# A change to a kernel

A Trainium2 kernel in raw Bass. Each change is traced through the code before it is run; then its result is given, and at the end why.

## The inputs

The reference program's inputs, by name, type and shape:

~~~text
x: float32 [64, 32, 256]
ctx_1024: float32 [64, 257, 256]
mask_BxS2_bf1: bool [64, 257]
L0_xattn_ln_x_g: float32 [256]
L0_xattn_ln_x_b: float32 [256]
L0_xattn_ln_l_g: float32 [256]
L0_xattn_ln_l_b: float32 [256]
L0_xattn_qn_g: float32 [64]
L0_xattn_kn_g: float32 [64]
L0_xattn_Wq: float32 [256, 1024]
L0_xattn_Wkv: float32 [256, 2048]
L0_xattn_Wout: float32 [1024, 256]
L0_xattn_bout: float32 [256]
L0_attn_Wq: float32 [256, 256]
L0_attn_Wk: float32 [256, 256]
L0_attn_Wv: float32 [256, 256]
L0_attn_Wo: float32 [256, 256]
L0_attn_qn_w: float32 [16]
L0_attn_kn_w: float32 [16]
L0_ffn_gate_w: float32 [256, 64]
L0_ffn_shared_gate_w: float32 [256, 1]
L0_ffn_shared_gate_up_w: float32 [256, 1024]
L0_ffn_shared_down_w: float32 [512, 256]
L0_ffn_expert_gate_up_w: float32 [64, 256, 256]
L0_ffn_expert_down_w: float32 [64, 128, 256]
L1_xattn_wq: float32 [256, 16, 64]
L1_xattn_wk: float32 [256, 16, 64]
L1_xattn_wv: float32 [256, 16, 64]
L1_xattn_wo: float32 [16, 64, 256]
L1_xattn_bo: float32 [256]
L1_attn_c_attn_w: float32 [768, 256]
L1_attn_c_attn_b: float32 [768]
L1_attn_q2l_w: float32 [32, 16]
L1_attn_q2l_b: float32 [32]
L1_attn_kv2l_w: float32 [32, 16]
L1_attn_kv2l_b: float32 [32]
L1_attn_l2o_w: float32 [16, 32]
L1_attn_l2o_b: float32 [16]
L1_attn_wqk_w: float32 [32, 32]
L1_attn_wqk_b: float32 [32]
L1_attn_cproj_w: float32 [256, 256]
L1_attn_cproj_b: float32 [256]
L1_ffn_weight: float32 [256, 256]
L1_ffn_aux_weight1: float32 [256, 256]
L1_ffn_aux_weight2: float32 [256, 256]
L1_ffn_bias: float32 [256]
~~~

## The kernel

This version passes the check below. Parts that the changes do not touch are left out, as marked.

~~~python
from collections import namedtuple
from contextlib import ExitStack, contextmanager
import numpy as np
import concourse.bass as bass
from concourse import mybir
F32 = mybir.dt.float32
BF16 = mybir.dt.bfloat16
U32 = mybir.dt.uint32
F32R = mybir.dt.float32r
U8 = mybir.dt.uint8
ALU = mybir.AluOpType
ACT = mybir.ActivationFunctionType
AX = mybir.AxisListType
P = 128
B, S, D = 64, 32, 256
NT = B * S // P
BT = P // S
FC = D // P
H, DH = 16, 64
INNER = H * DH
NP_ = INNER // P
CTX = 257
KF = 2
LEFT = CTX - KF * P
GB = 8
NG = B // GB
GT = GB * S
HC = H // BT
# ... lines 29 to 32 left out
PARTS = 3
# ... lines 34 to 36 left out
class Kit:
    def __init__(self, nc, ctx, dram):
        self.nc, self.dram, self.used = nc, dram, []
        self.all = ctx.enter_context(nc.psum_tensor("banks", [P, 8, 512], F32))
        self.bank = [self.all[:, 2 * i:2 * i + 2, :] for i in range(4)]
        self.X = ctx.enter_context(nc.sbuf_tensor("residual", [P, NT, D], F32))
        self.ident = ctx.enter_context(nc.sbuf_tensor("ident", [P, P], F32))
        self.ident16 = ctx.enter_context(nc.sbuf_tensor("ident16", [P, P], BF16))
# ... lines 45 to 56 left out
    def psum(self, i):
        return self.bank[i // 2][:, i % 2, :]
# ... lines 59 to 72 left out
def row_stats(nc, dve, rows, stats, mean_var, stats_done, aggr_done, base=0):
# ... lines 74 to 82 left out
class Norm:
    def __init__(self, kit, stage, stack):
        self.kit, self.nc = kit, kit.nc
# ... lines 86 to 95 left out
    def root(self, pool, first, count, calls):
        pool.wait_ge(self.s.kept, first + count)
        part = slice(first, first + count)
# ... lines 99 to 101 left out
    def rows(self, out, n, rstd=None):
# ... lines 103 to 115 left out
def past(engine, sem, value):
    if not isinstance(value, int) or value > 0:
        engine.wait_ge(sem, value)
class KeyedFront:
    RB, QB, KEYS = 4, 4, 4
    ROWS = KF * P
    TAIL = S + LEFT
    NK = ROWS + TAIL
    def __init__(self, kit, stack, stage, weights):
        self.kit, self.weights = kit, weights
        ROWS, NK = self.ROWS, self.NK
        self.m = kit.buffers(
            stack, q=([P, self.QB, NP_, S], F32), kT=([P, 2, NP_, NK], F32), mask=([P, 2, NK], BF16), one=([P, P], BF16), tails=([P, 2, D], F32R),
            raw=([P, 2, KF, D], F32), stats=([P, KF, 6], F32), mv=([P, 2, KF, 2], F32), rstd=([P, 2, KF], F32), rows=([P, self.RB, KF, D], F32),
# ... lines 130 to 136 left out
    def raw(self, engine, n, j):
# ... lines 138 to 145 left out
        for at, rows in ((0, d.lat_hi_b[n]), (S, d.lat_lo_b[n]), (2 * S, d.lat_hi_b[n]), (PARTS * S, d.last_parts[n])):
            engine.dma_start(self.m.tails[at:at + rows.shape[0], j % 2, :].bitcast(F32), rows).then_inc(self.stack_in[j % 2], 16)
def keyed_vector(front, dve):
    kit, nc, m, s, wk = front.kit, front.kit.nc, front.m, front.s, front.weights.mk
    RB, KEYS, ROWS, NK = front.RB, front.KEYS, front.ROWS, front.NK
# ... lines 151 to 176 left out
    def keys(n, k, i, banks=key_bank):
# ... lines 178 to 187 left out
def keyed_pool(front, pool):
    kit, nc, m, s, wk = front.kit, front.kit.nc, front.m, front.s, front.weights.mk
    RB, KEYS, ROWS, NK = front.RB, front.KEYS, front.ROWS, front.NK
# ... lines 191 to 206 left out
def keyed_scalar(front, act):
    kit, nc, m, s, wk = front.kit, front.kit.nc, front.m, front.s, front.weights.mk
    RB, KEYS, ROWS, NK = front.RB, front.KEYS, front.ROWS, front.NK
# ... lines 210 to 233 left out
def keyed_tensor(front, pe):
    kit, nc, m, s, wk = front.kit, front.kit.nc, front.m, front.s, front.weights.mk
    RB, KEYS, ROWS, NK = front.RB, front.KEYS, front.ROWS, front.NK
    rows_bank, norm_bank, key_bank, raw_in = front.rows_bank, front.norm_bank, front.key_bank, front.raw_in
    def rows_T(n, b):
        pe.wait_ge(s.rows, (n + 1) * KF)
        past(pe, s.x_lo, n)
        if not isinstance(n, int) or n >= 3:
            pe.wait_ge(s.mix1, n + (-3))
        for f in range(FC):
            for t in range(KF):
                mm = nc.tensor.transpose(rows_bank[:, f * ROWS + t * P:f * ROWS + (t + 1) * P], m.rows[:, b, t, f * P:(f + 1) * P], kit.ident[:])
        mm.then_inc(s.rT_ps, 1)
    def keys(n, k, i, banks=key_bank):
# ... lines 248 to 293 left out
    return named(dict(rows_T=rows_T, keys=keys, key_sums=key_sums, sums_T=sums_T, norms_T=norms_T, spread=spread))
def latent_queries(kit, cross, front, ahead):
    nc, d = kit.nc, kit.dram
    X = kit.X
    XP = 4
# ... lines 299 to 302 left out
    with kit.stage() as st:
        m = kit.buffers(
# ... lines 305 to 309 left out
            qT=([P, 2, BT, NP_, S], F32), kT=([P, 2, BT, NP_, S], F32), last=([B, D], F32), mvl=([B, 1, 2], F32), rl=([B, 1], F32),
# ... lines 311 to 313 left out
        s = kit.sems("lat", "w_in wk_in last_in valid_in half set ident16 stats aggr eps r1 r1sq var2 r2 r gain cent ln_ready hi lo lnT_ps lnT k_ps k_sq k_copied kss "
                     "q_ps q_sq q_copied qss rq_scaled rq rk_scaled rk qh kh qT_ps qT_low qT_high kT_ps kT last_cent passed lastn last_hi last3 lastT_ps lastT kl_ps kl_sq "
                     "kl_copied kl_ss rkl_scaled rkl klh klT_ps klT masked mask_out last_out sel_in high split")
        x_in = kit.several("lat", "x_in", XP)
        ln_stored, qT_stored, kT_stored = kit.pair("lat", "ln_stored"), kit.pair("lat", "qT_stored"), kit.pair("lat", "kT_stored")
        def past(engine, sem, value):
            if not isinstance(value, int) or value > 0:
                engine.wait_ge(sem, value)
        with nc.Block(no_gpsimd_drain=True) as block:
            @block.sync
            def _(sp):
                x_tiles = d.x.rearrange("(t p) d -> p t d", p=P)
                def rows(i):
                    part = slice(i * NT // XP, (i + 1) * NT // XP)
# ... lines 328 to 376 left out
            def _(dve):
# ... lines 378 to 387 left out
                def variances(tiles, count):
                    part = slice(tiles.start, tiles.stop)
# ... lines 390 to 393 left out
                def roots(tiles, count):
                    part = slice(tiles.start, tiles.stop)
# ... lines 396 to 521 left out
            def _(pool):
# ... lines 523 to 527 left out
                def first_roots(tiles, calls):
                    part = slice(tiles.start, tiles.stop)
                    hold(pool, s.aggr, tiles.stop, s.passed)
                    inv_root(nc, pool, kit.neg_half[:, 0:len(tiles)], m.r1[:, part], m.mv[:, part, 1], 1.0, LN_EPS, ALU.add, s.eps, calls + 1, s.r1)
                def second_roots(tiles, calls, count):
                    part = slice(tiles.start, tiles.stop)
# ... lines 534 to 583 left out
            def _(act):
                f = keyed_scalar(front, act)
                def rows_T(n, k):
                    act.wait_ge(s.lnT_ps, n + 1)
                    nc.scalar.copy(m.lnT[:, k].rearrange("p f t -> p (f t)"), kit.psum(0)[:, 0:FC * P]).then_inc(s.lnT, 1)
# ... lines 589 to 610 left out
                def keys_T(n, k, stores):
                    act.wait_ge(kT_stored[k], stores * 16)
                    for i, bank in enumerate((1, 6)):
                        act.wait_ge(s.kT_ps, n * 2 + (i + 1))
                        nc.scalar.copy(m.kT[:, k, :, i * HP:(i + 1) * HP, :], kit.psum(bank).rearrange("p (a b t) -> p b a t", a=HP, b=BT)).then_inc(s.kT, 1)
# ... lines 616 to 673 left out
            def _(pe):
# ... lines 675 to 677 left out
                def rows_T(n, k):
                    pe.wait_ge(s.ln_ready, n + 1)
                    past(pe, s.lnT, n)
                    for f in range(FC):
                        mm = nc.tensor.transpose(kit.psum(0)[:, f * P:(f + 1) * P], m.ln[:, k, f * P:(f + 1) * P], kit.ident[:])
                    mm.then_inc(s.lnT_ps, 1)
                def product(lhsT, rows, bank, w, done):
                    for half in range(2):
                        for f in range(FC):
                            mm = nc.tensor.matmul(kit.psum(bank + half)[0:rows, :], lhsT[:, f, :], w[:, f, half * 512:(half + 1) * 512], start=(f == 0), stop=(f == FC - 1))
                    mm.then_inc(done, 1)
# ... lines 689 to 705 left out
                def keys_T(n, k):
                    pe.wait_ge(s.kh, n + 1)
                    columns(m.key[:, k, 0:HP * P], 1, P, s.kT_ps)
                    pe.wait_ge(s.qT_low, n + 1)
                    columns(m.key[:, k, HP * P:INNER], 6, P, s.kT_ps)
# ... lines 711 to 779 left out
class CrossWeights:
    def __init__(self, kit, stack, stage, keyed):
        self.kit, self.keyed = kit, keyed
        self.m = kit.buffers(stack, wv=([P, FC, INNER], F32), wo=([P, NP_, D], F32), bo=([P, D], F32))
        if keyed:
            self.mk = kit.buffers(stack, wk_hi=([P, FC, INNER], F32R), wk_lo=([P, FC, INNER], F32R), sel=([P, 2, P], BF16),
                                  g_x=([P, D], F32), b_x=([P, D], F32), heads=([P, 2, S], F32))
            self.loaded, self.count = kit.semaphore(f"{stage}_loaded"), 16 * 6
        else:
            self.mp = kit.buffers(stack, wkT=([P, NP_, D], F32))
            self.first, self.first_count = kit.semaphore(f"{stage}_first"), 16 * 2
            self.loaded, self.count = kit.semaphore(f"{stage}_loaded"), 16 * 2
# ... lines 792 to 806 left out
def cross_keyed(kit, stage, weights, front, plain, after):
    nc, d = kit.nc, kit.dram
    X, wm, wk = kit.X, weights.m, weights.mk
    RB, QB, KEYS, ROWS, TAIL, NK = front.RB, front.QB, front.KEYS, front.ROWS, front.TAIL, front.NK
# ... lines 811 to 814 left out
    with kit.stage() as st:
        own = kit.buffers(
            st, oT=([P, NP_, GT], F32), mix=([P, FC, H, GT], F32), r_hi=([P, 2, KF, D], F32R), r_lo=([P, 2, KF, D], F32R),
            score=([P, HC, NK], F32), top=([P, HC], F32), ntop=([P, HC], F32), mass=([P, HC], F32), rmass=([P, HC], F32),
# ... lines 819 to 822 left out
        score, prob_bank, mix_bank = [kit.psum(i) for i in range(HC)], [kit.psum(i) for i in range(KF + 1)], [kit.psum(3), kit.psum(4)]
        out_bank = [kit.psum(4), kit.psum(5)]
        def place(h):
            return BT * (2 * (h // 8) + h % 2) + h // 2 % BT
# ... lines 827 to 832 left out
        with nc.Block(no_gpsimd_drain=True) as block:
# ... lines 834 to 855 left out
            def _(dve):
# ... lines 857 to 873 left out
                def probs_low(n):
# ... lines 875 to 877 left out
                    part = slice(2 * S, PARTS * S + LEFT)
# ... lines 879 to 961 left out
            def _(act):
# ... lines 963 to 974 left out
                def mixed(n, j):
# ... lines 976 to 1008 left out
            def _(pe):
                f = keyed_tensor(front, pe)
                def scores(n, k, j, loads):
# ... lines 1012 to 1036 left out
                def mix(n, k, f, loads):
                    part = slice(f * P, (f + 1) * P)
                    if f == 0:
                        pe.wait_ge(s.r_lo, n + 1)
                        pe.wait_ge(stack_in[k], loads * 64)
                    terms = [(r[:, k, t, part], p[:, t, :], done, n * KF + (t + 1)) for t, r, p, done in (
                        (0, m.r_hi, m.p_hi, s.p_hi), (0, m.r_lo, m.p_hi, None), (1, m.r_hi, m.p_hi, s.p_hi), (1, m.r_lo, m.p_hi, None),
                        (0, m.r_hi, m.p_lo, s.p_lo), (1, m.r_hi, m.p_lo, s.p_lo))]
                    terms.append((m.tails[:, k, part], m.p_tail[:], s.t_lo, n + 1))
                    for at, (lhsT, rhs, done, count) in enumerate(terms):
                        if f == 0 and done is not None:
                            pe.wait_ge(done, count)
                        mm = nc.tensor.matmul(mix_bank[f], lhsT, rhs, start=(at == 0), stop=(at == len(terms) - 1))
                    mm.then_inc(s.mix_ps, 1)
                def project(g, more):
# ... lines 1052 to 1055 left out
                    for i in range(NP_ // 2):
                        if i >= 2:
                            pe.wait_ge(s.o_dve if i % 2 else s.o_act, g * (NP_ // 4) + i // 2)
                        for pr in (2 * i, 2 * i + 1):
                            for half in range(2):
                                h = 2 * pr + half
                                for f in range(FC):
                                    mm = nc.tensor.matmul(key_bank[i % 2][half * DH:(half + 1) * DH, (pr % 2) * GT:(pr % 2 + 1) * GT],
                                                          wm.wv[:, f, h * DH:(h + 1) * DH], m.mix[:, f, place(h), :], start=(f == 0), stop=(f == FC - 1),
                                                          skip_group_check=True)
# ... lines 1066 to 1103 left out
def cross_plain(kit, stage, kept, weights, w_q, norm, turning, after):
    nc, d = kit.nc, kit.dram
    X, wm, wkT = kit.X, weights.m, weights.mp.wkT
    RB, TB = 4, 4
    HALF = HC // 2
    GN = GT // P
    with kit.stage() as st:
        with ExitStack() as before:
            rotary = RotaryProducts(kit, before, turning)
        m = kit.buffers(
            st, mix=([P, FC, H, GT], F32), qT=([P, NP_, GT], F32), qk=([P, FC, GB, H, S], F32),
# ... lines 1115 to 1125 left out
        score, spread = kit.bank[0:2], kit.bank[2]
# ... lines 1127 to 1133 left out
        def past(engine, sem, value):
            if value > 0:
                engine.wait_ge(sem, value)
# ... lines 1137 to 1141 left out
        with nc.Block(no_gpsimd_drain=True) as block:
# ... lines 1143 to 1162 left out
            def _(dve):
# ... lines 1164 to 1190 left out
                def normed(n, h):
                    k, part = n % 2, slice(h * HALF, (h + 1) * HALF)
# ... lines 1193 to 1327 left out
            def _(act):
                def rows_T(u, tiles):
                    act.wait_ge(s.xlT_ps, u + 1)
                    nc.scalar.copy(m.xlT[:, :, span(tiles)], kit.psum(6).rearrange("p (f t) -> p f t", f=FC)[:, :, span(tiles)]).then_inc(s.xlT, 1)
# ... lines 1332 to 1347 left out
                def mixed(n, j):
# ... lines 1349 to 1395 left out
            def _(pe):
                def rows_T(g, tiles, n):
                    pe.wait_ge(s.xl, g * GN + tiles.stop)
                    past(pe, s.mix0, n)
                    if g == 0:
                        past(pe, s.q_act, 2 * tiles.start)
                    for f in range(FC):
                        for i in tiles:
                            mm = nc.tensor.transpose(kit.psum(6)[:, f * GT + i * P:f * GT + (i + 1) * P], m.xl[:, i, f * P:(f + 1) * P], kit.ident[:])
                    mm.then_inc(s.xlT_ps, 1)
# ... lines 1406 to 1417 left out
                def scores(n, h):
                    j = n % GB
                    if h == 0:
                        pe.wait_ge(rowsT_in[n % TB], uses(n, TB) * 16)
                    for c in range(h * HALF, (h + 1) * HALF):
                        past(pe, s.p, (n - 1) * HC + c + 1)
                        for f in range(FC):
                            mm = nc.tensor.matmul(score[h][:, c - h * HALF, 0:CTX], m.qk[:, f, j, c * BT:(c + 1) * BT, :].rearrange("p h q -> p (h q)"),
                                                  m.rowsT[:, n % TB, f, :], start=(f == 0), stop=(f == FC - 1))
                        mm.then_inc(s.s_ps, 1)
# ... lines 1428 to 1435 left out
                def mix(n):
                    k = n % 2
                    pe.wait_ge(s.r_lo, n + 1)
                    past(pe, s.mix0, n)
                    past(pe, s.mix1, n)
                    for f in range(FC):
                        part = slice(f * P, (f + 1) * P)
                        terms = [(w[:, k, t, part], p[:, t, :], done, n * KF + (t + 1)) for t, w, p, done in (
                            (0, m.r_hi, m.p_hi, s.p_hi), (0, m.r_lo, m.p_hi, None), (1, m.r_hi, m.p_hi, s.p_hi), (1, m.r_lo, m.p_hi, None),
                            (0, m.r_hi, m.p_lo, s.p_lo), (1, m.r_hi, m.p_lo, s.p_lo))]
                        for at, (lhsT, rhs, done, count) in enumerate(terms):
                            if f == 0 and done is not None:
                                pe.wait_ge(done, count)
                            mm = nc.tensor.matmul(kit.bank[3][:, f, :], lhsT, rhs, start=(at == 0), stop=(at == len(terms) - 1))
                        mm.then_inc(s.mix_ps, 1)
# ... lines 1451 to 1470 left out
                def project(g):
                    pe.wait_ge(s.mix0, (g + 1) * GB)
                    pe.wait_ge(s.mix1, (g + 1) * GB)
                    for i in range(NP_ // 2):
                        if i >= 2:
                            pe.wait_ge(s.o_dve if i % 2 else s.o_act, g * (NP_ // 4) + i // 2)
                        for pr in (2 * i, 2 * i + 1):
                            for half in range(2):
                                h = 2 * pr + half
                                for f in range(FC):
                                    mm = nc.tensor.matmul(spread[half * DH:(half + 1) * DH, i % 2, (pr % 2) * GT:(pr % 2 + 1) * GT],
                                                          wm.wv[:, f, h * DH:(h + 1) * DH], m.mix[:, f, h, :], start=(f == 0), stop=(f == FC - 1),
                                                          skip_group_check=True)
# ... lines 1484 to 1533 left out
class PlainWeights:
    rotary = False
    def __init__(self, kit, stack):
        self.kit = kit
        self.m = kit.buffers(stack, w=([P, FC, 3 * D], F32), wo=([P, FC, D], F32), gain=([P, 2], F32))
        self.zeroed, self.loaded, self.count = kit.semaphore("plain_zeroed"), kit.semaphore("plain_loaded"), 16 * (4 + 2 * BT)
# ... lines 1540 to 1549 left out
class RotaryWeights:
    rotary = True
    def __init__(self, kit, stack):
        self.kit = kit
# ... lines 1554 to 1556 left out
        self.zeroed, self.loaded, self.count = kit.semaphore("rotary_zeroed"), kit.semaphore("rotary_loaded"), 16 * (5 + 8)
# ... lines 1558 to 1571 left out
        self.kit, self.out = kit, weights
# ... lines 1573 to 1588 left out
        nc, kit, m, s, w = self.kit.nc, self.kit, self.m, self.s, self.out.m.w
# ... lines 1590 to 1601 left out
        nc, kit, s, w = self.kit.nc, self.kit, self.s, self.out.m.w
# ... lines 1603 to 1607 left out
        nc, kit, m, s = self.kit.nc, self.kit, self.m, self.s
# ... lines 1609 to 1638 left out
        nc, kit, m, s = self.kit.nc, self.kit, self.m, self.s
# ... lines 1640 to 1661 left out
def self_attention(kit, stage, weights, norm, ahead, extra, after):
    nc = kit.nc
    X = kit.X
    rotary, wm = weights.rotary, weights.m
    LS = S ** -0.5
    EV = D // H
    VB = 5
    QK = 1024 if rotary else 512
    GN = GT // P
    with kit.stage() as st:
        m = kit.buffers(
            st, xl=([P, 2, D], F32), xlT=([P, 2, FC, P], F32), qk=([P, 2, 2 * H, S], F32), v=([P, VB, H, S], F32), qT=([P, 2, HC, P], F32), kT=([P, 2, HC, P], F32),
            score=([P, H, S], F32), top=([P, H], F32), prob=([P, H, S], F32), mass=([P, H], F32), rmass=([P, H], F32), pT=([P, 2, H, S], F32), yT=([P, FC, P], F32))
        if rotary:
            r = kit.buffers(st, one=([P, P], BF16), causal=([P, HC, S], BF16),
                            lat=([P, 2 * H, S], F32), turn=([P, 2 * H, S], F32), qrT=([P, 512], F32), qb=([P, 1], F32))
# ... lines 1678 to 1684 left out
        score = kit.all[:, 4:8, 0:P].rearrange("p a (c k) -> p a c k", c=HC)
        mixed = kit.all[:, 4:8, P:P + FC * S].rearrange("p b (f q) -> p b f q", f=FC)
        def place(h):
            return h % BT * HC + h // BT
        def past(engine, sem, value):
            if value > 0:
                engine.wait_ge(sem, value)
# ... lines 1692 to 1694 left out
        with nc.Block(no_gpsimd_drain=True) as block:
# ... lines 1696 to 1699 left out
            def _(dve):
# ... lines 1701 to 1708 left out
                def cosines(n):
                    past(dve, s.kT_ps, n - 1)
                    for done, i in ((0, 1), (1, 0)):
                        dve.wait_ge(s.qk_ps, n * 2 + i + 1)
                        if done:
                            dve.wait_ge(s.lat, n * 2 + 1)
                        nc.vector.tensor_tensor(m.qk[:, n % 2, i * H:(i + 1) * H, :].rearrange("p h (i e) -> p h i e", e=2),
                                                kit.psum(2 + i).rearrange("p (h i e) -> p h i e", h=H, e=2),
                                                wm.cos[:].unsqueeze(1).unsqueeze(3).to_broadcast([P, H, 16, 2]), ALU.mult).then_inc(s.cosed, 1)
                def queries_keys(n):
                    if rotary:
                        dve.wait_ge(s.cosed, n * 2 + 2)
                        dve.wait_ge(s.turned, n * 2 + 2)
                        nc.vector.tensor_tensor(m.qk[:, n % 2], m.qk[:, n % 2], r.turn[:], ALU.add).then_inc(s.qk, 1)
                    else:
                        if n < 2:
                            dve.wait_ge(s.zero, (first_qk, all_qk)[n])
                        dve.wait_ge(s.raw, n + 1)
                        dve.wait_ge(s.rss, n + 1)
                        past(dve, s.kT_ps, n - 1)
                        nc.vector.tensor_tensor(m.qk[:, n % 2, :, 0:16], r.raw[:, n % 2].rearrange("p (h e) -> p h e", e=16),
                                                r.rss[:, n % 2].unsqueeze(2).to_broadcast([P, 2 * H, 16]), ALU.mult).then_inc(s.qk, 1)
                def shifted(n):
                    dve.wait_ge(s.s_ps, n + 1)
                    nc.vector.tensor_reduce(m.top[:].rearrange("p (a c) -> p a c", a=BT), score, AX.X, ALU.max).then_inc(s.top, 1)
                    dve.wait_ge(s.top, n + 1)
                    past(dve, s.p, n)
                    nc.vector.tensor_tensor(m.score[:].rearrange("p (a c) k -> p a c k", a=BT), score,
                                            m.top[:].rearrange("p (a c) -> p a c", a=BT).unsqueeze(3).to_broadcast([P, BT, HC, S]), ALU.subtract).then_inc(s.shift, 1)
                def softmax(n):
# ... lines 1739 to 1745 left out
                    past(dve, s.y_ps, n - 1)
                    nc.vector.transpose(m.pT[:, n % 2].rearrange("p h q -> p (h q)"), m.prob[:].rearrange("p h k -> p (h k)")).then_inc(s.pT, 1)
# ... lines 1748 to 1754 left out
                def step(n, has):
                    if n == -4:
                        constants()
                    if has(1):
                        shifted(n + 1)
                    if has(-1):
                        add(n - 1)
                    if has(1):
                        softmax(n + 1)
                    if has(6):
# ... lines 1765 to 1767 left out
                    if has(3):
                        queries_keys(n + 3)
                    if has(4):
# ... lines 1771 to 1777 left out
                def constants():
                    dve.wait_ge(weights.loaded, weights.count)
                    if rotary:
                        nc.vector.tensor_scalar(r.qb[:], wm.wqkb[:], LS, None, ALU.mult).then_inc(s.qb, 1)
                        nc.vector.tensor_copy(r.causal[:], wm.causal[:].unsqueeze(1).to_broadcast([P, HC, S])).then_inc(s.masked, 1)
# ... lines 1783 to 1786 left out
            def _(pool):
                def inner(n):
                    if rotary:
                        pool.wait_ge(s.lat, n * 2 + 2)
                        past(pool, s.qk, n)
                        lat, turn = (x[:].rearrange("p h (i e) -> p h i e", e=2) for x in (r.lat, r.turn))
                        for e in range(2):
                            nc.gpsimd.tensor_tensor(turn[:, :, :, e], lat[:, :, :, 1 - e], wm.sin[:, e, :].unsqueeze(1).to_broadcast([P, 2 * H, 16]), ALU.mult).then_inc(s.turned, 1)
                    else:
                        pool.wait_ge(s.ss, n + 1)
                        past(pool, s.qk, n - 1)
# ... lines 1798 to 1801 left out
                def step(n, has):
                    if rotary and has(2):
                        bias(n + 2)
                    if has(4):
# ... lines 1806 to 1808 left out
                    if has(-2) and n % GN == 1:
# ... lines 1810 to 1815 left out
                if not rotary:
                    nc.gpsimd.memset(m.qk[:, 0], 0.0).then_inc(s.zero, 1)
                nc.gpsimd.memset(m.v[:, 1:VB], 0.0).then_inc(s.zero, 1)
                if not rotary:
                    nc.gpsimd.memset(m.qk[:, 1], 0.0).then_inc(s.zero, 1)
                steps(step)
            @block.scalar
            def _(act):
                def rows_T(n):
                    act.wait_ge(s.xlT_ps, n + 1)
                    past(act, s.qk_ps, (n - 1) * (2 if rotary else 1))
                    nc.scalar.copy(m.xlT[:, n % 2].rearrange("p f t -> p (f t)"), kit.psum(0)[:, 0:D]).then_inc(s.xlT, 1)
                def inner(n):
                    if rotary:
                        past(act, s.turned, n * 2)
                        for i in range(2):
                            act.wait_ge(s.qk_ps, n * 2 + i + 1)
                            if i == 1:
                                act.wait_ge(s.cosed, n * 2 + 1)
                            nc.scalar.copy(r.lat[:, i * H:(i + 1) * H, :], kit.psum(2 + i).rearrange("p (h l) -> p h l", h=H)).then_inc(s.lat, 1)
                    else:
                        act.wait_ge(s.qk_ps, n + 1)
                        past(act, s.ss, n)
                        nc.scalar.activation(r.sq[:], kit.psum(2), ACT.Square).then_inc(s.sq, 1)
                        past(act, s.qk, n - 1)
                        nc.scalar.copy(r.raw[:, n % 2], kit.psum(2)).then_inc(s.raw, 1)
                def values(n):
                    act.wait_ge(s.v_ps, n + 1)
                    if n < 2:
                        act.wait_ge(s.zero, (first_v, all_v)[n])
                    past(act, s.y_ps, n - VB + 1)
                    src = kit.psum(1)[:, D:2 * D].rearrange("p (a i e) -> p a i e", i=2, e=EV)
                    dst = m.v[:, n % VB].rearrange("p (a i) l -> p a i l", i=2)
                    for i in range(2):
                        nc.scalar.copy(dst[:, :, i, i * EV:(i + 1) * EV], src[:, :, i, :]).then_inc(s.v, 1)
                def queries_T(n):
                    act.wait_ge(s.qT_ps, n + 1)
                    if rotary:
                        past(act, s.qrT_ps, n)
                        nc.scalar.copy(r.qrT[:], kit.psum(2)).then_inc(s.qrT, 1)
                    else:
                        act.wait_ge(s.gain, 1)
                        past(act, s.s_ps, n - 1)
                        nc.scalar.activation(m.qT[:, n % 2].rearrange("p c t -> p (c t)"), kit.psum(2), ACT.Identity, scale=r.gain[:]).then_inc(s.qT, 1)
                def keys_T(n):
                    act.wait_ge(s.kT_ps, n + 1)
                    past(act, s.s_ps, n - 1)
                    nc.scalar.copy(m.kT[:, n % 2].rearrange("p c t -> p (c t)"), kit.psum(3)).then_inc(s.kT, 1)
                def latent_T(n):
                    act.wait_ge(s.qrT_ps, n + 1)
                    if n == 0:
                        act.wait_ge(s.qb, 1)
                    past(act, s.s_ps, n - 1)
                    nc.scalar.activation(m.qT[:, n % 2].rearrange("p c t -> p (c t)"), kit.psum(2), ACT.Identity, bias=r.qb[:], scale=LS).then_inc(s.qT, 1)
                def exps(n):
                    act.wait_ge(s.shift, n + 1)
                    past(act, s.pT, n)
                    nc.scalar.activation(m.prob[:].rearrange("p h k -> p (h k)"), m.score[:].rearrange("p h k -> p (h k)"), ACT.Exp).then_inc(s.p, 1)
                def mix_T(n):
                    act.wait_ge(s.y_ps, n + 1)
                    past(act, s.o_ps, n)
                    nc.scalar.copy(m.yT[:].rearrange("p f (b q) -> p b f q", b=BT), mixed).then_inc(s.yT, 1)
# ... lines 1878 to 1896 stand in the diff
                        extra.second_copy(act)
                steps(step)
            @block.tensor
            def _(pe):
                def rows_T(n):
                    pe.wait_ge(s.xl, n + 1)
                    past(pe, s.xlT, n)
                    for f in range(FC):
                        mm = nc.tensor.transpose(kit.psum(0)[:, f * P:(f + 1) * P], m.xl[:, n % 2, f * P:(f + 1) * P], kit.ident[:])
                    mm.then_inc(s.xlT_ps, 1)
                def product(out, n, columns, bias):
                    if rotary:
                        nc.tensor.matmul(out, r.one[:], wm.b[:, columns], start=True, stop=False)
                    for f in range(FC):
                        mm = nc.tensor.matmul(out, m.xlT[:, n % 2, f, :], w[:, f, columns], start=(f == 0 and not rotary), stop=(f == FC - 1))
                    return mm
                def values(n):
                    pe.wait_ge(s.xlT, n + 1)
# ... lines 1915 to 1976 stand in the diff
                    past(pe, s.x_add, n)
                    for f in range(FC):
# ... lines 1979 to 1999 stand in the diff
                        extra.second_product(pe)
                if rotary:
                    pe.wait_ge(s.one, 1)
                pe.wait_ge(weights.loaded, weights.count)
                steps(step)
class MapWeights:
    def __init__(self, kit, stack):
        self.kit = kit
        self.m = kit.buffers(stack, wT=([P, FC, D], F32), a1T=([P, FC, D], F32), a2=([P, FC, D], F32), b=([P, D], F32), a12=([P, FC, D], F32), w=([P, FC, D], F32))
        self.loaded, self.count = kit.semaphore("map_loaded"), 64
        self.a12_ps, self.a12, self.w_ps, self.w = (kit.semaphore(f"map_{n}") for n in ("a12_ps", "a12", "w_ps", "w"))
        self.bank = [kit.psum(6), kit.psum(7)]
    def load(self, engine):
        m, d = self.m, self.kit.dram
        for sb, src in ((m.wT, d.weightT), (m.a1T, d.aux1T), (m.a2, d.aux2)):
            engine.dma_start(sb[:], src.rearrange("(f p) n -> p f n", p=P)).then_inc(self.loaded, 16)
        engine.dma_start(m.b[:], d.map_b.partition_broadcast(P)).then_inc(self.loaded, 16)
    def product(self, lhsT, rhs, bank, done):
        for i in range(FC):
            for f in range(FC):
                mm = self.kit.nc.tensor.matmul(bank[:, i * D:(i + 1) * D], lhsT[:, f, i * P:(i + 1) * P], rhs[:, f, :], start=(f == 0), stop=(f == FC - 1))
        mm.then_inc(done, 1)
    def first_product(self, pe):
        pe.wait_ge(self.loaded, self.count)
        self.product(self.m.a1T, self.m.a2, self.bank[0], self.a12_ps)
    def second_product(self, pe):
        pe.wait_ge(self.a12, 1)
        self.product(self.m.wT, self.m.a12, self.bank[1], self.w_ps)
# ... lines 2028 to 2033 left out
def tanh_map(kit, weights, norm):
# ... lines 2035 to 2037 left out
    with kit.stage() as st:
        wm = weights.m
        m = kit.buffers(st, xl=([P, TB, D], F32), xlT=([P, TB, FC, P], F32), h=([P, TB, D], F32), y=([P, TB, D], F32), out=([P, TB, D], F32))
        s = kit.sems("map", "xl xlT_ps xlT h_ps h y out")
        stored = kit.several("map", "stored", TB)
        def past(engine, sem, value):
            if value > 0:
                engine.wait_ge(sem, value)
        with nc.Block(no_gpsimd_drain=True) as block:
# ... lines 2047 to 2078 left out
            def _(act):
                def rows_T(n):
                    act.wait_ge(s.xlT_ps, n + 1)
                    past(act, s.h_ps, n - TB + 1)
                    nc.scalar.copy(m.xlT[:, n % TB].rearrange("p f t -> p (f t)"), kit.psum(n % TB)[:, 0:D]).then_inc(s.xlT, 1)
# ... lines 2084 to 2092 left out
            def _(pe):
                def rows_T(n):
                    pe.wait_ge(s.xl, n + 1)
                    past(pe, s.xlT, n - TB + 1)
                    for f in range(FC):
                        mm = nc.tensor.transpose(kit.psum(n % TB)[:, f * P:(f + 1) * P], m.xl[:, n % TB, f * P:(f + 1) * P], kit.ident[:])
                    mm.then_inc(s.xlT_ps, 1)
                for n in range(AHEAD):
                    rows_T(n)
                for n in range(NT):
                    pe.wait_ge(s.xlT, n + 1)
                    past(pe, s.h, n - TB + 1)
                    for f in range(FC):
                        mm = nc.tensor.matmul(kit.psum(4 + n % TB)[:, 0:D], m.xlT[:, n % TB, f, :], wm.w[:, f, :], start=(f == 0), stop=(f == FC - 1))
# ... lines 2107 to 2109 left out
E_, TOPK, CAP = 64, 8, 128
# ... lines 2111 to 2114 left out
class MixtureWeights:
    def __init__(self, kit, stack):
        self.kit = kit
        self.m = kit.buffers(stack, wg=([P, FC, E_ + 1], F32), sgu=([P, FC, 2 * IS], F32), sd=([P, IS // P, D], F32), before=([P, P], F32),
                             rank=([P, NT], F32), first=([P, E_], F32), anti=([P, P], F32))
        self.loaded, self.count = kit.semaphore("moe_loaded"), 112
# ... lines 2121 to 2126 left out
class ExpertWeights:
    def __init__(self, kit, stack):
        self.kit = kit
        m = kit.buffers(stack, wgu=([P, E_ // 2, FC, 2 * I_], F32), wd=([I_, E_ // 2, D], F32))
        self.wgu, self.wd = m
        self.loaded, self.count = kit.semaphore("experts_early"), 2 * 16 * (E_ // 2)
    def load_one(self, engine, e, place, loaded):
        d = self.kit.dram
        engine.dma_start(self.wgu[:, place], d.expert_gu[e].rearrange("(f p) n -> p f n", p=P)).then_inc(loaded, 16)
        engine.dma_start(self.wd[:, place, :], d.expert_down[e]).then_inc(loaded, 16)
class RoutedRows:
    def __init__(self, kit, stack):
        self.kit = kit
        self.m = kit.buffers(stack, flat=([P, EB * ROUTED], F32))
        self.rows = self.m.flat[:].rearrange("p (b c) -> p b c", b=EB)
# ... lines 2142 to 2151 left out
def route(kit, weights, norm, kept, early, routed):
# ... lines 2153 to 2155 left out
    HALF = GN // 2
    SN, RT = IS // P, 8
    RING = {use: i for i, use in enumerate(
        [("rows", 0, 0), ("rows", 0, 1), ("rows", 1, 0), ("rows", 1, 1), ("rows", 2, 0), ("rows", 2, 1), ("keys", 0), ("rows", 3, 0), ("rows", 3, 1), ("keys", 1), ("keys", 2), ("keys", 3)])}
    with kit.stage() as st:
        wm = weights.m
        m = kit.buffers(
            st, ones=([P, P], BF16), before=([P, P], BF16), xlT=([P, FC, B * S], F32), logit=([P, NT, E_ + 1], F32), best=([P, NT, TOPK], F32),
            rest=([P, GT_, E_], F32), chosen=([P, NT, E_], BF16), keep=([P, GT_, E_], F32), place=([P, GT_, E_], F32), far=([P, E_], F32), spot=([P, GT_, TOPK], F32),
            key=([P, HALF, GT_, E_], F32), far_key=([P, HALF, GT_, 2, E_], F32), keyT=([P, HALF * GT_ * P], F32), order=([P, CAP], F32), orderT=([CAP, P], F32), token=([CAP, E_], F32),
            mass=([P, NT], F32), sgate=([P, NT], F32), gated=([P, 2, GS], F32), up=([P, 2, GS], F32), hid=([P, 2, SN, GS], F32))
        s = kit.sems("moe", "c_set xl ring_ps ring lg_ps logit best rest chosen place_ps far keep placed place key spot address shift e sgate_e sgate1 sgate weighed mass rmass w "
# ... lines 2168 to 2171 left out
        with nc.Block(no_gpsimd_drain=True) as block:
# ... lines 2173 to 2330 left out
            def _(act):
                def rows_T(g, half):
                    use, n = RING["rows", g, half], GT_ * g + 2 * half
                    act.wait_ge(s.ring_ps, use + 1)
                    nc.scalar.copy(m.xlT[:, :, n * P:(n + 2) * P], kit.psum(use % 2).rearrange("p (f t) -> p f t", f=FC)).then_inc(s.ring, 1)
                def keys_T(g):
                    use, part = RING["keys", g], slice(DH * (g // HALF), DH * (g // HALF) + E_)
                    act.wait_ge(s.ring_ps, use + 1)
                    nc.scalar.copy(m.keyT[part, (g % HALF) * GS:(g % HALF + 1) * GS], kit.psum(use % 2)[part, :]).then_inc(s.ring, 1)
# ... lines 2340 to 2378 left out
            def _(pe):
                def rows_T(g, half):
                    use, n = RING["rows", g, half], GT_ * g + 2 * half
                    pe.wait_ge(s.xl, n + 2)
                    if use >= 2:
                        pe.wait_ge(s.ring, use - 1)
                    for f in range(FC):
                        for i in range(2):
                            mm = nc.tensor.transpose(kit.psum(use % 2)[:, (2 * f + i) * P:(2 * f + i + 1) * P], rows_[:, (n + i) % RT, f * P:(f + 1) * P], kit.ident[:])
                    mm.then_inc(s.ring_ps, 1)
# ... lines 2389 to 2415 left out
                def keys_T(g):
                    use = RING["keys", g]
                    pe.wait_ge(s.key, g + 1)
                    pe.wait_ge(s.ring, use - 1)
                    for i in range(GT_):
                        if g < HALF:
                            mm = nc.tensor.transpose(kit.psum(use % 2)[0:E_, i * P:(i + 1) * P], m.key[:, g, i, :], kit.ident[:])
                        else:
                            mm = nc.tensor.transpose(kit.psum(use % 2)[:, i * P:(i + 1) * P], m.far_key[:, g - HALF, i].rearrange("p h e -> p (h e)"), kit.ident[:])
                    mm.then_inc(s.ring_ps, 1)
# ... lines 2426 to 2498 left out
        rows, rows_in, stored = routed.rows, routed.rows_in, kit.several("exp", "stored", OB)
# ... lines 2500 to 2541 left out
                def rows_T(e):
                    act.wait_ge(s.rT_ps, e + 1)
                    if e >= 2:
                        act.wait_ge(s.gu_ps, e - 1)
                    nc.scalar.copy(m.rowsT[:, e % 2].rearrange("p f t -> p (f t)"), kit.psum(e % 2)[:, 0:FC * CAP]).then_inc(s.rT, 1)
# ... lines 2547 to 2561 left out
                def rows_T(e):
                    pe.wait_ge(rows_in[e % EB], 16 * (e // EB + 1))
                    if e >= 2:
                        pe.wait_ge(s.rT, e - 1)
                    for f in range(FC):
                        mm = nc.tensor.transpose(kit.psum(e % 2)[:, f * CAP:(f + 1) * CAP], rows[:, e % EB, f * P:(f + 1) * P], kit.ident[:])
                    mm.then_inc(s.rT_ps, 1)
# ... lines 2569 to 2595 left out
def build(nc, dram):
    d = dram
    with ExitStack() as ctx:
        kit = Kit(nc, ctx, dram)
        with kit.stage() as outer:
            norms = named({stage: Norm(kit, stage, outer) for stage in ("sa0", "moe", "lq1", "sa1", "map")})
            kept = kit.buffers(outer, token=([CAP, E_], U32), address=([P, NT, TOPK], U32))
            with kit.stage() as st:
# ... lines 2604 to 2610 left out
                mix = MixtureWeights(kit, st)
# ... lines 2612 to 2621 left out
def kernel(**inputs):
# ... lines 2623 to 2658 left out
    for i in ("hi", "lo"):
        lat = nc.dram_tensor(f"scratch_lat_{i}", (B * S, D), F32, kind="Internal").ap()
# ... lines 2661 to 2673 left out
~~~

## The check

Each version is built for the chip and then run in the instruction-level simulator with its race detector on. The run must end, and the outputs must be finite and agree with the reference within bounds. A version can fail by a data race, a semaphore race, a deadlock, NaN or inf, wrong values, a read of memory that it has not written, or a refusal by the build. The simulator fills memory that was never written with NaN and refuses most reads of bytes that still belong to an earlier tile. The race detector takes semaphore waits and drains, with what follows from them, as order. Queue order serves between TensorE's matmuls and transposes, except in the row-tile case below; on another engine it does not order a compute instruction's write after an earlier compute instruction's read, whatever the distance. It also counts as data races, when nothing orders them, two engines on one PSUM bank and 32-partition quadrant, reads included; two matmuls from different row tiles of one tiling mode into one bank and quadrant; and two Pool instructions in which different Q7 cores both read or both write the same 16 partitions, the cores being counted from each operand's start partition. A wait on an engine's compute instruction covers its earlier compute instructions. Most reads of SBUF or PSUM bytes last written under another tensor's name are refused, padding included.

## Change 1, to the kernel above

~~~diff
--- before.py
+++ after.py
@@ -1878,19 +1878,19 @@
                 def step(n, has):
                     if has(2):
                         queries_T(n + 2)
+                    if has(2):
+                        keys_T(n + 2)
                     if has(1):
                         exps(n + 1)
-                    if has(2):
-                        keys_T(n + 2)
                     if has(5):
                         rows_T(n + 5)
-                    if has(0):
-                        mix_T(n)
                     if rotary and has(2):
                         latent_T(n + 2)
                     if has(4):
                         values(n + 4)
                         inner(n + 4)
+                    if has(0):
+                        mix_T(n)
                     if extra is not None and n == -4:
                         extra.first_copy(act)
                     if extra is not None and n == -3:
@@ -1915,62 +1915,67 @@
                     past(pe, s.x_add, n - 4)
                     past(pe, s.v, n * 2)
                     product(kit.psum(1)[:, D:2 * D], n, slice(QK, QK + D), rotary).then_inc(s.v_ps, 1)
-                def project(n):
-                    pe.wait_ge(s.xlT, n + 1)
-                    past(pe, s.qT, n - 1)
-                    past(pe, s.kT, n - 1)
-                    if rotary:
-                        past(pe, s.lat, n * 2)
-                        past(pe, s.cosed, n * 2)
-                    else:
-                        past(pe, s.raw, n)
-                    for i in range(QK // 512):
-                        product(kit.psum(2 + i), n, slice(i * 512, (i + 1) * 512), rotary).then_inc(s.qk_ps, 1)
-                def queries_keys_T(n, more):
-                    pe.wait_ge(s.qk, n + 1)
-                    if more:
+                def project(n, i):
+                    if i == 0:
+                        pe.wait_ge(s.xlT, n + 1)
+                        past(pe, s.qT, n - 1)
+                        past(pe, s.kT, n - 1)
                         if rotary:
-                            pe.wait_ge(s.lat, n * 2 + 4)
-                            pe.wait_ge(s.cosed, n * 2 + 4)
+                            past(pe, s.lat, n * 2)
+                            past(pe, s.cosed, n * 2)
                         else:
-                            pe.wait_ge(s.raw, n + 2)
-                    for i, done in enumerate((s.qT_ps, s.kT_ps)):
-                        for c in range(HC):
-                            mm = nc.tensor.transpose(kit.psum(2 + i)[:, c * P:(c + 1) * P], m.qk[:, n % 2, (i * HC + c) * BT:(i * HC + c + 1) * BT, :].rearrange("p h l -> p (h l)"), kit.ident[:])
-                        mm.then_inc(done, 1)
+                            past(pe, s.raw, n)
+                    product(kit.psum(2 + i), n, slice(i * 512, (i + 1) * 512), rotary).then_inc(s.qk_ps, 1)
+                def queries_keys_T(n, part, more):
+                    if part == 0:
+                        pe.wait_ge(s.qk, n + 1)
+                        if more:
+                            if rotary:
+                                pe.wait_ge(s.lat, n * 2 + 4)
+                                pe.wait_ge(s.cosed, n * 2 + 4)
+                            else:
+                                pe.wait_ge(s.raw, n + 2)
+                    i = part // 2
+                    for c in (part % 2 * 2, part % 2 * 2 + 1):
+                        mm = nc.tensor.transpose(kit.psum(2 + i)[:, c * P:(c + 1) * P], m.qk[:, n % 2, (i * HC + c) * BT:(i * HC + c + 1) * BT, :].rearrange("p h l -> p (h l)"), kit.ident[:])
+                    if part % 2 == 1:
+                        mm.then_inc((s.qT_ps, s.kT_ps)[i], 1)
                 def latent_T(n):
                     pe.wait_ge(s.qrT, n + 1)
                     nc.tensor.matmul(kit.psum(2), wm.wqk[:], r.qrT[:], start=True, stop=True).then_inc(s.qrT_ps, 1)
-                def scores(n):
-                    if n == 0 and extra is not None:
-                        pe.wait_ge(extra.w, 1)
-                    pe.wait_ge(s.qT, n + 1)
-                    pe.wait_ge(s.kT, n + 1)
-                    past(pe, s.yT, n - 1)
-                    if rotary:
-                        if n == 0:
-                            pe.wait_ge(s.masked, 1)
+                def scores(n, eighth):
+                    if eighth == 0:
+                        if n == 0 and extra is not None:
+                            pe.wait_ge(extra.w, 1)
+                        pe.wait_ge(s.qT, n + 1)
+                        pe.wait_ge(s.kT, n + 1)
+                        past(pe, s.yT, n - 1)
+                        if rotary:
+                            if n == 0:
+                                pe.wait_ge(s.masked, 1)
+                            for a in range(BT):
+                                nc.tensor.matmul(kit.all[:, 4 + a, 0:P], kit.ident16[:], r.causal[:].rearrange("p c k -> p (c k)"), start=True, stop=False, skip_group_check=True)
+                    c = eighth // 2
+                    for b in (eighth % 2 * 2, eighth % 2 * 2 + 1):
                         for a in range(BT):
-                            nc.tensor.matmul(kit.all[:, 4 + a, 0:P], kit.ident16[:], r.causal[:].rearrange("p c k -> p (c k)"), start=True, stop=False, skip_group_check=True)
-                    for c in range(HC):
+                            rows, tokens = slice(a * S, (a + 1) * S), slice(b * S, (b + 1) * S)
+                            mm = nc.tensor.matmul(score[tokens, a, c, :], m.qT[rows, n % 2, c, tokens], m.kT[rows, n % 2, c, tokens],
+                                                  start=not rotary, stop=True, skip_group_check=True)
+                    if eighth == 7:
+                        mm.then_inc(s.s_ps, 1)
+                def mix(n, eighth, more):
+                    if eighth == 0:
+                        pe.wait_ge(s.pT, n + 1)
+                        if more:
+                            pe.wait_ge(s.shift, n + 2)
+                    f, i = eighth // 4, eighth // 2 % 2
+                    for a in (eighth % 2 * 2, eighth % 2 * 2 + 1):
                         for b in range(BT):
-                            for a in range(BT):
-                                rows, tokens = slice(a * S, (a + 1) * S), slice(b * S, (b + 1) * S)
-                                mm = nc.tensor.matmul(score[tokens, a, c, :], m.qT[rows, n % 2, c, tokens], m.kT[rows, n % 2, c, tokens],
-                                                      start=not rotary, stop=True, skip_group_check=True)
-                    mm.then_inc(s.s_ps, 1)
-                def mix(n, more):
-                    pe.wait_ge(s.pT, n + 1)
-                    if more:
-                        pe.wait_ge(s.shift, n + 2)
-                    for f in range(FC):
-                        for i in range(2):
-                            for a in range(BT):
-                                for b in range(BT):
-                                    rows, part, h = slice(b * S, (b + 1) * S), slice(a * S, (a + 1) * S), f * 2 * BT + 2 * a + i
-                                    mm = nc.tensor.matmul(mixed[part, b, f, :], m.v[rows, n % VB, h, :], m.pT[rows, n % 2, place(h), :],
-                                                          start=(i == 0), stop=(i == 1), skip_group_check=True)
-                    mm.then_inc(s.y_ps, 1)
+                            rows, part, h = slice(b * S, (b + 1) * S), slice(a * S, (a + 1) * S), f * 2 * BT + 2 * a + i
+                            mm = nc.tensor.matmul(mixed[part, b, f, :], m.v[rows, n % VB, h, :], m.pT[rows, n % 2, place(h), :],
+                                                  start=(i == 0), stop=(i == 1), skip_group_check=True)
+                    if eighth == 7:
+                        mm.then_inc(s.y_ps, 1)
                 def output(n):
                     pe.wait_ge(s.yT, n + 1)
                     pe.wait_ge(s.v, min(n + 5, NT) * 2)
@@ -1979,21 +1984,24 @@
                         mm = nc.tensor.matmul(kit.psum(1)[:, 0:D], m.yT[:, f, :], wm.wo[:, f, :], start=(f == 0), stop=(f == FC - 1))
                     mm.then_inc(s.o_ps, 1)
                 def step(n, has):
-                    if has(1):
-                        scores(n + 1)
-                    if has(2):
-                        queries_keys_T(n + 2, has(3))
-                    if has(5):
-                        rows_T(n + 5)
+                    for e in range(8):
+                        if has(1):
+                            scores(n + 1, e)
+                        if e == 0 and has(5):
+                            rows_T(n + 5)
+                        if e >= 4 and has(2):
+                            queries_keys_T(n + 2, e - 4, has(3))
                     if has(-1):
                         output(n - 1)
-                    if has(0):
-                        mix(n, has(1))
-                    if rotary and has(2):
-                        latent_T(n + 2)
-                    if has(4):
-                        values(n + 4)
-                        project(n + 4)
+                    for e in range(8):
+                        if has(0):
+                            mix(n, e, has(1))
+                        if rotary and e == 1 and has(2):
+                            latent_T(n + 2)
+                        if e == 3 and has(4):
+                            values(n + 4)
+                        if e in (4, 5) and has(4) and e - 4 < QK // 512:
+                            project(n + 4, e - 4)
                     if extra is not None and n == -4:
                         extra.first_product(pe)
                     if extra is not None and n == -3:
~~~

### Trace

1. The diff, hunk by hunk.
   - Scalar `step`: `keys_T(n+2)` moves ahead of `exps(n+1)`. `mix_T(n)` moves behind `latent_T`, `values`, `inner`. Buffers kT, prob, yT; banks 2 to 7 and 1.
   - `project(n, i)`: one 512-column half per call, waits at `i == 0`; banks 2, 3; `s.qk_ps`.
   - `queries_keys_T(n, part, more)`: four parts of two transposes; banks 2, 3; `s.qT_ps`, `s.kT_ps`.
   - `scores(n, eighth)`: eight parts of eight matmuls; banks 4 to 7, columns 0:128; `s.s_ps`.
   - `mix(n, eighth, more)`: eight parts of eight matmuls; banks 4 to 7, columns 128:192; `s.y_ps`.
   - Tensor `step`: scores interleaved with `rows_T` and the transposes; mix interleaved with `latent_T`, `values`, `project`.

2. Do the split loops cover the same work?
   - Scores: eighth 0 gives c=0, b=0,1; eighth 3 gives c=1, b=2,3; eighth 7 gives c=3, b=2,3. That is 64 matmuls in the old order, with one increment on the last.
   - Mix: eighth 0 is f=0, i=0, a=0,1; eighth 2 is f=0, i=1, a=0,1; eighth 5 is f=1, i=0, a=2,3; eighth 7 is f=1, i=1, a=2,3. The old order f, i, a, b is kept.
   - Transposes: part 0 is i=0, c=0,1; part 1 is i=0, c=2,3 with `qT_ps`; parts 2 and 3 do the same for i=1 with `kT_ps`.
   - `project`: e=4 gives i=0; e=5 gives i=1 only when QK is 1024, since `e - 4 < QK // 512`.
   
   Counts per tile are unchanged.

3. Does an interleaved instruction clear the accumulate bits of an open group? The Trainium skill's PSUM page says `first_mm` clears the bits of the bank on the quadrants written. Mix holds pairs open in banks 4 to 7 from i=0 to i=1. Between mix's parts come `latent_T` (bank 2, after e=1), `values` (bank 1, after e=3), `project` (banks 2, 3). Rotary scores hold the causal product open in banks 4 to 7; between come `rows_T` (bank 0) and the transposes (banks 2, 3). No foreign start lands in banks 4 to 7. A start for f=1 clears bits of f=0 columns only after f=0's i=1 matmuls.

4. Could different row tiles meet in one bank and quadrant? Scores with rows a write `score[tokens, a, ...]`, bank 4+a. Mix with rows b writes `mixed[part, b, ...]`, bank 4+b. Each row tile keeps its own bank, and the interleaved 128-row neighbours (`rows_T`, the transposes, `latent_T`, `values`, `project`) write banks 0 to 3.

5. Does the new mix interleaving close a cycle with Scalar? Take n=4.
   - Tensor: scores(5) with `rows_T(9)` and transposes(6), output(3), mix(4) e0, e1, latent_T(6), e2, e3, values(8), e4, project(8,0), e5, project(8,1), e6, e7.
   - Scalar: queries_T(6), keys_T(6), exps(5), rows_T(9), latent_T(6), values(8), inner(8), mix_T(4).
   - Scalar `values(8)` needs `v_ps` 9, posted after e3. `inner(8)` needs `qk_ps` 17 and 18, posted by e5, and `cosed` 17. `mix_T(4)` needs `y_ps` 5, posted at e7. The Scalar order follows the Tensor order.
   - Tensor `project(8,0)` needs `qT` 7, from Scalar latent_T(6), which needs `qrT_ps` 7, posted after e1. It needs `kT` 7, from keys_T(6). It needs `lat` 16 and `cosed` 16, tile 7 work.
   
   None of these asks for a later item.

6. Does `keys_T(6)` before `exps(5)` block Vector? It needs `kT_ps` 7, from transposes part 3 at e=7 of the scores loop. That needs `qk` 7, `lat` 16, `cosed` 16, all from tiles up to 7 in the previous step. exps(5) needs `shift` 6, after `s_ps` 6. Mix(4) needs `pT` 5, from Vector's preceding step, and `shift` 6. So exps(5) is later but nothing earlier requires it. `cosines(8)` needs `kT_ps` 7 and `qk_ps` 18; both posts precede mix(4)'s end. Part of Vector's step is left out, including the place where cosines is called; the printed waits show no demand for `yT` of the same tile.

7. Is `rows_T(9)` early at e=0 safe? It needs `xl` 10 and `xlT` 9. The second orders Scalar's read of bank 0 for tile 8 before the new transposes. Scalar's `rows_T(9)` writes slot 1 of xlT after `qk_ps` 16, so project(7) and, earlier on Tensor, values(7) have finished. The producer of `xl` is in omitted Vector lines; no printed wait ties tile 9 to the transposes of tile 6 that used to precede this call.

8. Banks 4 to 7 across engines, with `mix_T` later.
   - scores(6) waits `yT` 5 at eighth 0, so mix_T(4)'s read is over before any part writes.
   - mix(4) waits `shift` 6, so both Vector reads by shifted(5) are over before mix writes.
   - shifted(6) waits `s_ps` 7, whose matmuls follow that `yT` wait.
   
   Scalar and Vector do not read those banks together.

9. Banks 2 and 3. Transposes(6) part 0 waits `lat` 16 and `cosed` 16, so both readers of project(7) have finished, and parts 1 to 3 follow on the same queue. queries_T(6) may read bank 2 while parts 2 and 3 write bank 3; those are different banks. `latent_T(6)` writes bank 2 after `qrT` 7. `project(8,1)` has no wait of its own; the `kT` 7 wait in its i=0 call precedes it. Without rotary, `raw` 8 covers the earlier Square and `qT` 7 the copy of the transposes. These close the banks.

10. Bank 1 and reused buffers.
   - values(8) waits `x_add` 4 and `v` 16, so add(3) and Scalar's reads of tile 7 are over. output(4) later waits `v` 18, so values(8)'s copies are over.
   - v slot 3 (tiles 3 and 8) is rewritten after `y_ps` 4, posted at mix(3)'s eighth 7.
   - kT slot 0 for tile 6 is rewritten after `s_ps` 5, the end of scores(4).
   - qk slot 0 is rewritten by cosines(8) after `kT_ps` 7, posted only by part 3.
   - yT is rewritten by mix_T(4) after `o_ps` 4.

11. First and last trips. At n=-4 there are rows_T(1), values(0), project(0), then `extra.first_product` in bank 6. scores(0) comes at n=-1 and waits `extra.w` at eighth 0. At n=NT-1=15, `has(1)` is false, so mix(15) skips the `shift` wait; no scores(16) exists, and `pT` 16 follows exps(15), which follows `shift` 16. At n=16, output(15) waits `v` min(20,16)*2 = 32 and `yT` 16. All are reachable.

12. Weighing. No new buffer or operand appears, and every signal sits on the last instruction of its group. The riskiest new arrangement is `mix_T(n)` behind `inner(n+4)`; it closes because project(n+4) is issued inside mix(n), before `y_ps`, and `past(pe, s.yT, n - 1)` still guards scores. The remaining doubt is the omitted Vector and Pool lines. The forecast is a pass.

Verdict before the run: it passes the check (chance of passing: 88 in 100).

### Result

The version failed with a data race.

~~~text
PsumBankConflict: PSUM bank conflict (core 0): PE WRITE(banks) and the earlier DVE READ(banks) both use PSUM bank 4, partitions 0-31, and nothing orders them: the earlier instruction is DVE instruction #2386 and engine PE is only synchronized with DVE instructions through #2377.
Prior Instruction I-23047 : DVE TensorTensor wait:S[sa0_top]>=1 out=[dt.float32@score_22981_set:[[512, 128], [1, 512]]] in=[dt.float32@banks_set+2048:[[4096, 128], [512, 4], [1, 128]], dt.float32@top_22982_set:[[16, 128], [1, 16], [0, 32]]] op=AluOpType.subtract  update:S[sa0_shift]++1
Current Instruction I-24184 :  PE Matmult wait:S[sa0_kT]>=2 out=[dt.float32@banks_set+2048:[[4096, 32], [1, 32]]] in=[dt.float32@kT_22980_set+512:[[1024, 32], [1, 32]], dt.float32@qT_22979_set+512:[[1024, 32], [1, 32]]] start_tensor_calc=True stop_tensor_calc=True tile_size=(32, 32) tile_position=(0, 0) 
~~~

## Trying a fix

The earlier instruction is `shifted(0)`'s subtract (`sa0_top` at least 1), reading banks 4 to 7. The current one, with `sa0_kT` at least 2 and both operands at +512 (slot 1), is the first matmul of `scores(1)`, into bank 4. Its `past(pe, s.yT, n - 1)` is `yT` 0, hence no wait. From tile 2 on, `mix(n - 2)` has already waited `shift` n. No mix precedes `scores(1)`. Before the change Scalar ran `exps(0)`, which waits `shift` 1, ahead of `keys_T(1)`, so `kT` 2 carried that order. Moving `keys_T(n + 2)` ahead of `exps(n + 1)` removed it. A repair must order `scores(n)` after `shift` n. A direct wait at eighth 0 does so before the rotary causal matmuls too, and keeps the new Scalar order.

~~~diff
--- before.py
+++ after.py
@@ -1950,4 +1950,5 @@
                         pe.wait_ge(s.qT, n + 1)
                         pe.wait_ge(s.kT, n + 1)
+                        past(pe, s.shift, n)
                         past(pe, s.yT, n - 1)
                         if rotary:
~~~

`scores(1)` now waits `shift` 1, so both Vector reads by `shifted(0)` end before banks 4 to 7 are written. For tile 0 there is no wait, and from tile 2 the wait repeats one already met in mix. `shifted(0)` needs only `s_ps` 1, so no cycle appears, and `shift` n+1 follows `scores(n)`, so the count cannot race. The remaining risk is another order that `kT` or the late `mix_T` used to carry into left-out lines. Chance of passing: 88 in 100.

The patched version passed the check.

The run confirms that `past(pe, s.shift, n)` ends the race and that no other fault shows in the check; the patched version was not run on a chip. It cures the fault and keeps all of the change. Only `scores(1)` of the stage without rotary needs the wait: elsewhere `mix(n - 2)`, or in the rotary stage `latent_T(1)` behind `exps(0)`, already gives that order. No printed place needs the same mend.

## Why change 1 failed

The rule comes from the check: two engines on one PSUM bank and 32-partition quadrant race unless ordered, reads included.

A run on a chip could go wrong too: the Trainium skill's PSUM page says a TensorE write colliding with a VectorE read raises `PSUM_COLLISION` and can give the reader wrong data. The write could also replace tile 0's scores before the subtract.

The trace in hindsight. Step 6 says "So exps(5) is later but nothing earlier requires it." That holds at n=4, but fails for `exps(0)`, whose wait `scores(1)` relied on. The step looked only for cycles, and did not ask what `kT` had carried.

Step 8 then checked `scores(6)` against `mix_T(4)`, mix(4) against shifted(5), and shifted(6) against its own matmuls. It never set the next tile's scores against the subtract of the tile before: scores(6) against shifted(5), which mix(4)'s wait `shift` 6 happens to close. Step 11 ran `scores(0)` and skipped `scores(1)`, the one call that follows a subtract while no mix has run. The printed `step` bodies, `exps`, `mix` and `shifted` show this.

Step 12 leaned on `past(pe, s.yT, n - 1)`, which "still guards scores"; at n = 1 that line emits no wait. It also called the move of `mix_T` the riskiest, though the move of `keys_T` took the order away, and put its remaining doubt in left-out lines, though the deciding ones are printed. The work counts in step 2 and the accumulate-bit argument in step 3 hold.

To carry over. When a signalling instruction moves ahead of one that waits on another engine, list every waiter of its semaphore and find what else orders their accesses after that other engine's reads and writes. Do it at the first trip too, where `past` emits nothing and the loop's other waits have not yet run.
